# A change to a kernel

A Trainium2 kernel in raw Bass. Each change is traced through the code before it is run; then its result is given, and at the end why.

## The inputs

From the reference program:

~~~python
kernel_name = 'mk_xattn_ffn_d2_seqx_r2_b8a53c'
~~~

The reference program's inputs, by name, type and shape:

~~~text
x: float32 [16, 100, 512]
ctx_1024: float32 [16, 722, 512]
L0_xattn_Wq: float32 [1024, 512]
L0_xattn_bq: float32 [1024]
L0_xattn_Wk: float32 [1024, 512]
L0_xattn_bk: float32 [1024]
L0_xattn_Wv: float32 [1024, 512]
L0_xattn_bv: float32 [1024]
L0_xattn_Wo: float32 [512, 1024]
L0_xattn_bo: float32 [512]
L0_ffn_Wg: float32 [512, 8]
L0_ffn_W1: float32 [8, 512, 2048]
L0_ffn_b1: float32 [8, 2048]
L0_ffn_W2: float32 [8, 2048, 512]
L0_ffn_b2: float32 [8, 512]
L1_xattn_Wq: float32 [512, 512]
L1_xattn_bq: float32 [512]
L1_xattn_Wkv: float32 [512, 1024]
L1_xattn_bkv: float32 [1024]
L1_xattn_Wproj: float32 [512, 512]
L1_xattn_bproj: float32 [512]
L1_ffn_Wr: float32 [512, 8]
L1_ffn_br: float32 [8]
L1_ffn_W1: float32 [8, 512, 512]
L1_ffn_b1: float32 [8, 512]
L1_ffn_W2: float32 [8, 512, 512]
L1_ffn_b2: float32 [8, 512]
~~~

## The kernel

This version passes the check below. Parts that the changes do not touch are left out, as marked.

~~~python
from contextlib import ExitStack
import concourse.bass as bass
from concourse import mybir
import numpy as np
F32 = mybir.dt.float32
F32R = mybir.dt.float32r
F16 = mybir.dt.float16
BF16 = mybir.dt.bfloat16
I32 = mybir.dt.int32
U32 = mybir.dt.uint32
ALU = mybir.AluOpType
ACT = mybir.ActivationFunctionType
AX_X = mybir.AxisListType.X
P = 128
NB = 16
NQ = 100
NT = NB * NQ
NK = 722
D = 512
DC = D // P
KT = 6
KR = 121
NKP = KT * KR
KA = 362
KH = NK // 2
KPAD = 724
TW = 512
TT = TW // P
E = 8
REP = P // E
EPS = 1e-5
SLOT_MAX = 200
ROWS = NT + SLOT_MAX
TABLE_W = D + E
def f32(ap):
    return ap.bitcast(F32)
# ... lines 37 to 46 stand in the diff
        self.eng, self.sem, self.start, self.n = eng, sem, start, 0
    def step(self, ins):
        self.n += 1
        ins.then_inc(self.sem, 1)
    def wait(self):
        self.eng.wait_ge(self.sem, self.start + self.n)
    def link(self, ins):
        self.step(ins)
        self.wait()
def wait_first(eng, sem, value, passed):
    eng.wait_ge(sem, value)
    eng.sem_inc(passed, 1)
class Stage:
    def __init__(self, nc, ctx, tag):
        self.nc, self.ctx, self.tag = nc, ctx, tag
        self.sems = []
        ctx.callback(self.clear)
    def clear(self):
        if self.sems:
            self.nc.clear_and_free_semaphores(self.sems)
            self.nc.all_engine_barrier()
    def sb(self, name, shape, dt):
        return self.ctx.enter_context(self.nc.sbuf_tensor(f"{self.tag}_{name}", shape, dt))
    def ps(self, name, shape, dt=F32):
        return self.ctx.enter_context(self.nc.psum_tensor(f"{self.tag}_{name}", shape, dt))
    def sem(self, name):
        self.sems.append(self.nc.alloc_semaphore(f"{self.tag}_{name}"))
        return self.sems[-1]
def layernorm_stats(nc, dve, chain, x_all, bufs, var_ready, std_ready):
    stats, moments, veps, std, rstd, tmp = bufs
    for b in range(NB):
        ins = nc.vector.bn_stats(stats[:, b, :], x_all[:, b, :])
    chain.link(ins)
    for b in range(NB):
        ins = nc.vector.bn_aggr(moments[:, b, :], stats[:, b, :])
    chain.link(ins)
    nc.vector.tensor_scalar(veps[:], moments[:, :, 1], EPS, None, ALU.add).then_inc(var_ready, 1)
    dve.wait_ge(std_ready, 1)
    chain.link(nc.vector.reciprocal(rstd[:], std[:]))
    chain.link(nc.vector.tensor_tensor(tmp[:], rstd[:], rstd[:], ALU.mult))
    chain.link(nc.vector.tensor_tensor(tmp[:], tmp[:], veps[:], ALU.mult))
    chain.link(nc.vector.tensor_scalar(tmp[:], tmp[:], -0.5, 1.5, ALU.mult, ALU.add))
    chain.link(nc.vector.tensor_tensor(rstd[:], rstd[:], tmp[:], ALU.mult))
def layernorm_buffers(st):
    return (st.sb("stats", [NQ, NB, 6], F32), st.sb("moments", [NQ, NB, 2], F32), st.sb("veps", [NQ, NB], F32),
            st.sb("std", [NQ, NB], F32), st.sb("rstd", [NQ, NB], F32), st.sb("newton", [NQ, NB], F32))
def setup_stage(nc, ident):
    with ExitStack() as ctx:
        st = Stage(nc, ctx, "setup")
# ... lines 96 to 105 left out
def query_stage(nc, tag, ident, x_rows, wq_t, bq_cols, scale, queries):
    T = wq_t.shape[1] // P
    CG = 4
    NG = NB // CG
    with ExitStack() as ctx:
        st = Stage(nc, ctx, tag)
# ... lines 112 to 114 left out
        xt_hi = st.sb("xt_hi", [P, DC, NT], F32R)
        xt_lo = st.sb("xt_lo", [P, DC, NT], F32R)
        w_raw = st.sb("w_raw", [P, DC, T * P], F32)
        w_hi = st.sb("w_hi", [P, DC, T * P], F32R)
        w_lo = st.sb("w_lo", [P, DC, T * P], F32R)
        bias = st.sb("bias", [P, T], F32)
# ... lines 121 to 123 left out
        xp = [st.ps(f"xp{i}", [P, DC, P]) for i in range(2)]
        qp = [st.ps(f"qp{i}", [P, CG * NQ]) for i in range(4)]
# ... lines 126 to 128 left out
        w_hi_done, w_lo_done, bias_done = st.sem("w_hi_done"), st.sem("w_lo_done"), st.sem("bias_done")
        q_done, q_val_done, q_hi_done, q_lo_done = (st.sem(n) for n in ("q_done", "q_val_done", "q_hi_done", "q_lo_done"))
        q_stored = [st.sem(f"q_stored{i}") for i in range(2)]
        with nc.Block() as block:
            @block.sync
            def _(sp):
                sp.dma_start(x_all[:], x_rows.rearrange("(b p) d -> p b d", p=NQ)).then_inc(x_in, 16)
                sp.dma_start(w_raw[:], wq_t.rearrange("(c p) n -> p c n", p=P)).then_inc(w_in, 16)
                sp.dma_start(bias[:], bq_cols).then_inc(b_in, 16)
# ... lines 138 to 144 left out
            def _(pool):
                pool.wait_ge(w_in, 16)
                nc.gpsimd.tensor_copy(w_hi[:], w_raw[:]).then_inc(w_hi_done, 1)
                pool.wait_ge(w_hi_done, 1)
                nc.gpsimd.tensor_tensor(w_lo[:], w_raw[:], f32(w_hi[:]), ALU.subtract).then_inc(w_lo_done, 1)
            @block.vector
            def _(dve):
                def split_low(b):
                    dve.wait_ge(xt_hi_done, b + 1)
                    cols = slice(b * NQ, (b + 1) * NQ)
                    nc.vector.tensor_tensor(xt_lo[:, :, cols], xp[b % 2][:, :, 0:NQ], f32(xt_hi[:, :, cols]),
                                            ALU.subtract).then_inc(xt_lo_done, 1)
# ... lines 157 to 159 left out
                for b in range(NB):
                    nc.vector.tensor_scalar(x_all[:, b, :], x_all[:, b, :], moments[:, b, 0:1], rstd[:, b:b + 1],
                                            ALU.subtract, ALU.mult).then_inc(xn_ready, 1)
# ... lines 163 to 166 left out
                nc.vector.tensor_scalar(bias_s[:], bias[:], scale, None, ALU.mult).then_inc(bias_done, 1)
                with dve.Fori(0, NG) as g:
                    for t in range(T):
# ... lines 170 to 172 left out
                        val = q_val[:, t % 2].rearrange("p (b q) -> p b q", b=CG)
                        nc.vector.tensor_copy(q_out[:, t % 2, :, 0, :], val).then_inc(q_hi_done, 1)
                        dve.wait_ge(q_hi_done, n + 1)
                        nc.vector.tensor_tensor(q_out[:, t % 2, :, 1, :], val, f32(q_out[:, t % 2, :, 0, :]),
                                                ALU.subtract).then_inc(q_lo_done, 1)
            @block.scalar
            def _(act):
                act.wait_ge(var_ready, 1)
                nc.scalar.activation(std[:], veps[:], ACT.Sqrt).then_inc(std_ready, 1)
                for b in range(NB):
                    act.wait_ge(xt_done, b + 1)
                    nc.scalar.activation(xt_hi[:, :, b * NQ:(b + 1) * NQ], xp[b % 2][:, :, 0:NQ],
                                         ACT.Copy).then_inc(xt_hi_done, 1)
                act.wait_ge(bias_done, 1)
                with act.Fori(0, NG) as g:
                    for t in range(T):
                        n = g * T + t
                        act.wait_ge(q_done, n + 1)
                        if t >= 2:
                            act.wait_ge(q_lo_done, n - 1)
                        elif T >= 2:
                            act.wait_ge(q_lo_done, (g * T) * 1 + 0)
                        nc.scalar.activation(q_val[:, t % 2], qp[t % 4][:], ACT.Identity, bias=bias_s[:, t:t + 1],
                                             scale=scale).then_inc(q_val_done, 1)
            @block.tensor
            def _(pe):
                for b in range(NB):
                    pe.wait_ge(xn_ready, b + 1)
                    if b >= 2:
                        pe.wait_ge(xt_lo_done, b - 1)
                    for c in range(DC):
                        last = nc.tensor.transpose(xp[b % 2][:, c, 0:NQ], x_all[:, b, c * P:(c + 1) * P],
                                                   ident[0:NQ, 0:NQ])
                    last.then_inc(xt_done, 1)
                pe.wait_ge(xt_lo_done, NB)
                pe.wait_ge(w_lo_done, 1)
                with pe.Fori(0, NG) as g:
                    cols = bass.ds(g * (CG * NQ), CG * NQ)
                    for t in range(T):
                        if t >= 4:
                            pe.wait_ge(q_val_done, g * T + t - 3)
                        else:
                            pe.wait_ge(q_val_done, g * T)
                        product(nc, qp[t % 4][:], [
                            ((w_hi[:, c, t * P:(t + 1) * P], w_lo[:, c, t * P:(t + 1) * P]),
                             (xt_hi[:, c, cols], xt_lo[:, c, cols])) for c in range(DC)]).then_inc(q_done, 1)
def attention_pass(nc, tag, ident, first_tile, HP, ctx_t, wk_t, wv_t, bk_cols, bv_cols, queries, attended):
    HD = P // HP
# ... lines 221 to 233 stand in the diff
    def slot_count(b, u):
        return (b + 1) * UN + (order.index(u) - 1)
    def unit_count(b, u):
        return slot_count(b - u[3], u)
    def bank_free(b, u):
        n = order.index(u)
        before = [m for m in range(n) if m % BANKS == n % BANKS]
        if before:
            return slot_count(b, order[before[-1]])
        last = [m for m in range(UN) if m % BANKS == n % BANKS][-1]
        return slot_count(b, order[last]) - UN
    with ExitStack() as ctx:
        st = Stage(nc, ctx, tag)
        wk_hi, wk_lo, wv_hi, wv_lo = (st.sb(n, [P, DC, TW], F32R) for n in ("wk_hi", "wk_lo", "wv_hi", "wv_lo"))
        c_raw = st.sb("c_raw", [P, DC, NKP], F32)
        c_hi = st.sb("c_hi", [P, 2, DC, NKP], F32R)
        c_lo = st.sb("c_lo", [P, 2, DC, NKP], F32R)
        k_hi = st.sb("k_hi", [P, TT, KPAD], F32R)
        k_lo = st.sb("k_lo", [P, TT, KPAD], F32R)
        v_hi = st.sb("v_hi", [KR, 2, KT, TW], F32R)
        v_lo = st.sb("v_lo", [KR, 2, KT, TW], F32R)
        q_in = st.sb("q_in", [P, NH, 2, NQ], F32R)
        work = st.sb("work", [P, 4 * TW], F32)
        w_raw = work[:, :].rearrange("p (c n) -> p c n", c=DC)
        probs = work[0:NQ, 0:2 * NKP].rearrange("p (a n) -> p a n", a=2)
        pt_hi = st.sb("pt_hi", [KR, KT, HP, NQ], F32R)
        pt_lo = st.sb("pt_lo", [KR, KT, HP, NQ], F32R)
        o_t = st.sb("o_t", [P, 2, TT, NQ], F32)
        bk = st.sb("bk", [P, TT], F32)
        bv = st.sb("bv", [P, TT], F32)
        neg_max = st.sb("neg_max", [NQ, 2], F32)
# ... lines 265 to 271 stand in the diff
        b_in, zeroed = st.sem("b_in"), st.sem("zeroed")
        ctx_in, ctx_hi_done, ctx_split = st.sem("ctx_in"), st.sem("ctx_hi_done"), st.sem("ctx_split")
        unit_done, unit_hi, unit_lo = st.sem("unit_done"), st.sem("unit_hi"), st.sem("unit_lo")
        q_loaded = [st.sem(f"q_loaded{t}") for t in range(TT)]
        s_done, max_done, exp_done, inv_done, p_done = (st.sem(n) for n in ("s_done", "max_done", "exp_done", "inv_done", "p_done"))
        t_done, t_hi, t_lo = st.sem("t_done"), st.sem("t_hi"), st.sem("t_lo")
        pv_done, o_done = st.sem("pv_done"), st.sem("o_done")
        o_stored = [st.sem(f"o_stored{i}") for i in range(2)]
        passed = st.sem("passed")
        def head(b, k):
            return b * NH + k
        def group(b, t):
# ... lines 284 to 309 stand in the diff
                if s[0] == "turn" and out and out[-1][0] == "scores" and s[2] != out[-1][1]:
                    out.insert(len(out) - 1, s)
                else:
                    out.append(s)
            return out
        def batches(eng, program):
            with eng.Fori(0, NB // 2 - 1) as i:
                program(i * 2, 0, False)
                program(i * 2 + 1, 1, False)
            program(NB - 2, 0, False)
            program(NB - 1, 1, True)
        with nc.Block() as block:
            @block.sync
            def _(sp):
                def load_ctx(b):
                    sp.dma_start(c_raw[:], ctx_t[bass.ds(b, 1)].rearrange("o (c p) k -> p (o c) k", p=P)).then_inc(ctx_in, 16)
                def load_q(b, t):
                    for j in range(HP):
                        rows = slice(j * HD, (j + 1) * HD)
                        sp.dma_start(f32(q_in[rows, t * HP + j]),
                                     queries[rows, bass.ds(b, 1), first_tile + t].rearrange("p o a q -> p (o a) q")
                                     ).then_inc(q_loaded[t], 16)
                sp.dma_start(w_raw, wk_t.rearrange("(c p) n -> p c n", p=P)).then_inc(w_in, 16)
                load_ctx(0)
                sp.dma_start(bk[:], bk_cols).then_inc(b_in, 16)
                sp.dma_start(bv[:], bv_cols).then_inc(b_in, 16)
                sp.wait_ge(zeroed, 1)
                for t in range(TT):
                    load_q(0, t)
                sp.wait_ge(w_hi_done, 1)
                sp.wait_ge(w_lo_done, 1)
                sp.dma_start(w_raw, wv_t.rearrange("(c p) n -> p c n", p=P)).then_inc(w_in, 16)
                sp.wait_ge(ctx_split, 1)
                load_ctx(1)
                def program(b, par, last):
                    if not isinstance(b, int):
                        sp.wait_ge(ctx_split, b + 2)
                        load_ctx(b + 2)
                    if not last:
                        for t in range(TT):
                            sp.wait_ge(s_done, head(b, (t + 1) * HP - 1) + 1)
                            load_q(b + 1, t)
                    sp.wait_ge(o_done, group(b, TT - 1) + 1)
                    sp.dma_start(attended[:, bass.ds(b, 1), first_tile:first_tile + TT].rearrange("p o t q -> p (o t) q"),
                                 o_t[:, par]).then_inc(o_stored[par], 16)
                batches(sp, program)
                for par in range(2):
                    sp.wait_ge(o_stored[par], 16 * NB // 2)
            @block.gpsimd
            def _(pool):
                def split_ctx(b, par):
                    wait_first(pool, ctx_in, b * 16 + 16, passed)
# ... lines 362 to 368 stand in the diff
                        b = i * 2 + par
                        pool.wait_ge(unit_done, slot_count(b - 2, K(3, 1, 0)))
# ... lines 371 to 379 stand in the diff
                    if kind == "k":
                        lo, n = (0, KA) if half == 0 else (KA, NK - KA)
# ... lines 382 to 394 stand in the diff
                pe.wait_ge(ctx_split, 1)
                seen_v = False
                for n, u in enumerate(sorted((u for u in order if u[3]), key=order.index)):
                    if u[0] == "v" and not seen_v:
                        seen_v = True
                        pe.wait_ge(w_hi_done, 2)
                        pe.wait_ge(w_lo_done, 2)
                    free = bank_free(-1, u)
                    unit(-1, u, free if free > 0 else None)
                def program(b, par, last):
                    par_of[0] = par
                    for s in slots(b, par, last):
                        if s[0] == "scores":
                            k = s[1]
                            t = k // HP
                            g = head(b, k)
# ... lines 411 to 420 stand in the diff
                            g = head(s[1], s[2])
                            pe.wait_ge(p_done, g + 1)
                            pe.wait_ge(t_lo, g)
                            for j in range(KT):
                                mm = nc.tensor.transpose(tp[0:KR, j // 3, (j % 3) * NQ:(j % 3 + 1) * NQ],
# ... lines 426 to 435 stand in the diff
                            cols = slice(t * P, (t + 1) * P)
                            pe.wait_ge(t_lo, head(vb, (t + 1) * HP - 1) + 1)
                            if t == 0:
                                pe.wait_ge(unit_lo, unit_count(vb, V(5)))
                            pe.wait_ge(o_done, group(vb, t))
                            product(nc, pv[:, 0:HP * NQ], [
                                ((v_hi[:, vp, j, cols], v_lo[:, vp, j, cols]), (pt_hi[:, j], pt_lo[:, j]))
                                for j in range(KT)]).then_inc(pv_done, 1)
                batches(pe, program)
            @block.scalar
# ... lines 446 to 451 stand in the diff
                def unit(count, u, par):
                    kind, t, half, rel = u
                    act.wait_ge(unit_done, count)
                    if kind == "k":
                        lo, n = (0, KA) if half == 0 else (KA, NK - KA)
                        ins = nc.scalar.activation(k_hi[:, t, lo:lo + n], up[bank_of[u]][:, 0:n], ACT.Identity,
                                                   bias=bk[:, t:t + 1])
                    else:
                        ins = nc.scalar.activation(v_hi[:, (par + rel) % 2, t], up[bank_of[u]][0:KR, :], ACT.Copy)
                    ins.then_inc(unit_hi, 1)
                for u in order:
                    if u[3]:
                        unit(slot_count(-1, u), u, 1)
                def program(b, par, last):
                    steps = list(slots(b, par, last))
                    for s in reorder(steps):
                        if s[0] == "scores":
                            k = s[1]
# ... lines 470 to 476 stand in the diff
                            act.wait_ge(t_done, g + 1)
# ... lines 478 to 484 stand in the diff
            def _(dve):
# ... lines 486 to 494 stand in the diff
                def unit(count, u, par):
                    kind, t, half, rel = u
                    dve.wait_ge(unit_hi, count)
                    if kind == "k":
                        lo, n = (0, KA) if half == 0 else (KA, NK - KA)
                        ins = nc.vector.scalar_tensor_tensor(out=k_lo[:, t, lo:lo + n], in0=up[bank_of[u]][:, 0:n],
                                                             scalar=bk[:, t:t + 1], in1=f32(k_hi[:, t, lo:lo + n]),
                                                             op0=ALU.add, op1=ALU.subtract)
                    else:
                        vp = (par + rel) % 2
                        ins = nc.vector.tensor_tensor(v_lo[:, vp, t], up[bank_of[u]][0:KR, :], f32(v_hi[:, vp, t]),
                                                      ALU.subtract)
                    ins.then_inc(unit_lo, 1)
                for u in order:
                    if u[3]:
                        unit(slot_count(-1, u), u, 1)
                def normalise(b, k):
                    g = head(b, k)
                    dve.wait_ge(exp_done, g + 1)
                    nc.vector.reciprocal(row_inv[:, k % 2:k % 2 + 1], row_sum[:, k % 2:k % 2 + 1]).then_inc(inv_done, 1)
                    dve.wait_ge(inv_done, g + 1)
                    nc.vector.tensor_scalar(probs[:, k % 2, 0:NK], probs[:, k % 2, 0:NK], row_inv[:, k % 2:k % 2 + 1],
                                            None, ALU.mult).then_inc(p_done, 1)
                def program(b, par, last):
                    waiting = None
                    for s in slots(b, par, last):
                        if s[0] == "scores":
# ... lines 522 to 528 stand in the diff
                                normalise(b, k)
                                waiting = None
                        elif s[0] == "turn":
                            g = head(s[1], s[2])
                            dve.wait_ge(t_hi, g + 1)
                            h = s[2] % HP
                            nc.vector.tensor_tensor(pt_lo[:, :, h, :].rearrange("p (a j) q -> p a j q", a=2),
                                                    tp[0:KR, :, 0:3 * NQ].rearrange("p a (j q) -> p a j q", j=3),
                                                    f32(pt_hi[:, :, h, :]).rearrange("p (a j) q -> p a j q", a=2),
                                                    ALU.subtract).then_inc(t_lo, 1)
# ... lines 539 to 547 stand in the diff
                            if t == 0:
                                dve.wait_ge(o_stored[op], pair_of(vb, op) * 16)
                            for j in range(HP):
                                rows = slice(j * HD, (j + 1) * HD)
                                ins = nc.vector.tensor_scalar(o_t[rows, op, t, :], pv[rows, j * NQ:(j + 1) * NQ],
                                                              bv[rows, t:t + 1], None, ALU.add)
                            ins.then_inc(o_done, 1)
                def pair_of(b, par):
                    return pair[0]
                pair = [0]
                with dve.Fori(0, NB // 2 - 1) as i:
                    pair[0] = i
                    program(i * 2, 0, False)
                    program(i * 2 + 1, 1, False)
                pair[0] = NB // 2 - 1
                program(NB - 2, 0, False)
                program(NB - 1, 1, True)
def output_stage(nc, tag, ident, x_rows, wo_t, bo, attended, wg, bg_cols, acc, table, logits_t, logits, gated):
    T = wo_t.shape[0] // P
    CG = 4
    NG = NB // CG
    with ExitStack() as ctx:
        st = Stage(nc, ctx, tag)
        x_all = st.sb("x", [NQ, NB, D], F32)
        ln = layernorm_buffers(st)
        stats, moments, veps, std, rstd, _ = ln
        bo_all = st.sb("bo", [NQ, D], F32)
        zero = st.sb("zero", [NQ, TABLE_W], F32)
        g_raw = st.sb("g_raw", [P, DC, P], F32)
        g_hi = st.sb("g_hi", [P, DC, P], F32R)
        g_lo = st.sb("g_lo", [P, DC, P], F32R)
        bg = st.sb("bg", [P, 1], F32)
        step = st.sem("step")
        x_in, w_in, b_in, o_in = st.sem("x_in"), st.sem("w_in"), st.sem("b_in"), [st.sem(f"o_in{i}") for i in range(2)]
        x_done = st.sem("x_done")
        with ExitStack() as inner:
            it = Stage(nc, inner, tag + "a")
            w_raw = it.sb("w_raw", [P, T, D], F32)
            w_hi = it.sb("w_hi", [P, T, D], F32R)
            w_lo = it.sb("w_lo", [P, T, D], F32R)
            o_raw = it.sb("o_raw", [P, 2, T, NQ], F32)
            o_hi = it.sb("o_hi", [P, 2, T, NQ], F32R)
            o_lo = it.sb("o_lo", [P, 2, T, NQ], F32R)
            yp = [it.ps(f"yp{i}", [P, D]) for i in range(2)]
            w_hi_done, w_lo_done, g_hi_done, g_lo_done = (it.sem(n) for n in ("w_hi_done", "w_lo_done", "g_hi_done", "g_lo_done"))
            o_hi_done, o_lo_done, y_done, x_biased = (it.sem(n) for n in ("o_hi_done", "o_lo_done", "y_done", "x_biased"))
            with nc.Block() as block:
                @block.sync
                def _(sp):
                    sp.dma_start(w_raw[:], wo_t.rearrange("(t p) n -> p t n", p=P)).then_inc(w_in, 16)
# ... lines 598 to 608 left out
                def _(pool):
                    pool.wait_ge(w_in, 16)
                    nc.gpsimd.tensor_copy(w_hi[:], w_raw[:]).then_inc(w_hi_done, 1)
# ... lines 612 to 614 left out
                    nc.gpsimd.tensor_tensor(g_lo[:], g_raw[:], f32(g_hi[:]), ALU.subtract).then_inc(g_lo_done, 1)
                    pool.wait_ge(g_lo_done, 1)
                @block.scalar
                def _(act):
                    with act.Fori(0, NB // 2) as i:
                        for par in range(2):
                            act.wait_ge(o_in[par], i * 16 + 16)
                            act.wait_ge(y_done, i * 2)
                            nc.scalar.activation(o_hi[:, par], o_raw[:, par], ACT.Copy).then_inc(o_hi_done, 1)
                @block.vector
                def _(dve):
                    nc.vector.memset(zero[:], 0.0)
                    dve.wait_ge(w_hi_done, 1)
                    nc.vector.tensor_tensor(w_lo[:], w_raw[:], f32(w_hi[:]), ALU.subtract).then_inc(w_lo_done, 1)
# ... lines 629 to 638 left out
                    with dve.Fori(0, NB // 2) as i:
                        for par in range(2):
# ... lines 641 to 643 left out
                            nc.vector.tensor_tensor(o_lo[:, par], o_raw[:, par], f32(o_hi[:, par]),
                                                    ALU.subtract).then_inc(o_lo_done, 1)
# ... lines 646 to 649 left out
                def _(pe):
                    pe.wait_ge(w_hi_done, 1)
                    pe.wait_ge(w_lo_done, 1)
                    with pe.Fori(0, NB // 2) as i:
                        for par in range(2):
# ... lines 655 to 657 left out
                            product(nc, yp[par][0:NQ, :], [
                                ((o_hi[:, par, t], o_lo[:, par, t]), (w_hi[:, t], w_lo[:, t])) for t in range(T)
                            ]).then_inc(y_done, 1)
        with ExitStack() as inner:
            it = Stage(nc, inner, tag + "b")
            xn = it.sb("xn", [NQ, NB, D], F32)
            xt_hi = it.sb("xt_hi", [P, DC, NT], F32R)
            xt_lo = it.sb("xt_lo", [P, DC, NT], F32R)
            xp = [it.ps(f"xp{i}", [P, DC, P]) for i in range(2)]
            lp = [it.ps(f"lp{i}", [P, CG * NQ]) for i in range(2)]
            tp = it.ps("tp", [P, NB, E])
# ... lines 669 to 679 left out
            with nc.Block() as block:
# ... lines 681 to 695 left out
                def _(dve):
                    chain = Chain(dve, step)
                    layernorm_stats(nc, dve, chain, x_all, ln, var_ready, std_ready)
                    def split_low(b):
                        dve.wait_ge(xt_hi_done, b + 1)
                        cols = slice(b * NQ, (b + 1) * NQ)
                        nc.vector.tensor_tensor(xt_lo[:, :, cols], xp[b % 2][:, :, 0:NQ], f32(xt_hi[:, :, cols]),
                                                ALU.subtract).then_inc(xt_lo_done, 1)
                    for b in range(NB):
                        nc.vector.tensor_scalar(xn[:, b, :], x_all[:, b, :], moments[:, b, 0:1], rstd[:, b:b + 1],
                                                ALU.subtract, ALU.mult).then_inc(xn_ready, 1)
# ... lines 707 to 719 left out
                    if gated:
                        dve.wait_ge(lt_copied, 1)
                        chain.link(nc.vector.tensor_reduce(top[:], logits[:], AX_X, ALU.max))
                        nc.vector.tensor_tensor(soft[:], logits[:], top[:, :].unsqueeze(2).broadcast_to([NQ, NB, E]),
                                                ALU.subtract).then_inc(shifted, 1)
# ... lines 725 to 732 left out
                def _(act):
                    act.wait_ge(var_ready, 1)
                    nc.scalar.activation(std[:], veps[:], ACT.Sqrt).then_inc(std_ready, 1)
                    for b in range(NB):
                        act.wait_ge(xt_done, b + 1)
                        nc.scalar.activation(xt_hi[:, :, b * NQ:(b + 1) * NQ], xp[b % 2][:, :, 0:NQ],
                                             ACT.Copy).then_inc(xt_hi_done, 1)
                    if gated:
                        act.wait_ge(shifted, 1)
                        nc.scalar.activation(soft[:], soft[:], ACT.Exp).then_inc(soft_ready, 1)
# ... lines 743 to 746 left out
                def _(pe):
                    for b in range(NB):
# ... lines 749 to 751 left out
                        for c in range(DC):
# ... lines 753 to 755 left out
                    for g in range(NG):
# ... lines 757 to 760 left out
                        product(nc, lp[g % 2][:], [((g_hi[:, c], g_lo[:, c]), (xt_hi[:, c, cols], xt_lo[:, c, cols]))
                                                   for c in range(DC)]).then_inc(l_done, 1)
# ... lines 763 to 766 left out
def route_stage(nc, tag, ident, logits_t, logits, choose, slots, capacity, slot_rows):
    NS = slots // NQ
    EXP_ONES = 0x7F800000
    with ExitStack() as ctx:
        st = Stage(nc, ctx, tag)
# ... lines 772 to 779 left out
        count_ps = st.ps("count_ps", [P, NB, E])
        rows_ps = st.ps("rows_ps", [P, E * NS, 2])
# ... lines 782 to 788 left out
        if choose == "tokens":
# ... lines 790 to 793 left out
            part = st.sb("part", [P, 8], I32)
# ... lines 795 to 800 left out
            cut = st.sb("cut", [P, 2 * E], F32)
# ... lines 802 to 805 left out
            sum_ps = st.ps("sum_ps", [P, 8])
            cut_ps = st.ps("cut_ps", [P, 2 * E])
# ... lines 808 to 821 left out
        def search(dve, chain):
# ... lines 823 to 828 left out
            for j in range(8):
                ins = nc.vector.tensor_scalar(part[:, j:j + 1], lane[:], 28 - 4 * j, None, ALU.logical_shift_left)
# ... lines 831 to 843 left out
            for j in range(8):
                chain.link(nc.vector.tensor_tensor(cand[:, 0:1], prefix[:], part[:, j:j + 1], ALU.bitwise_or))
# ... lines 846 to 874 left out
        with nc.Block() as block:
# ... lines 876 to 897 left out
            def _(dve):
# ... lines 899 to 923 left out
                ps = rows_ps[0:NQ].rearrange("p (e s) c -> p e s c", e=E)
                dm = dummy[:, :].unsqueeze(1).broadcast_to([NQ, E, NS])
                chain.link(nc.vector.tensor_tensor(tmp2[:], ps[:, :, :, 1], dm, ALU.mult))
                chain.link(nc.vector.tensor_tensor(tmp3[:], dm, tmp2[:], ALU.subtract))
                chain.link(nc.vector.tensor_tensor(tmp2[:], ps[:, :, :, 0], tmp3[:], ALU.add))
# ... lines 929 to 950 left out
def ffn_stage(nc, tag, ident, table, acc, slot_rows, w1, b1_cols, w2, b2, slots, act_func):
    NS = slots // NQ
    FF = w1.shape[2]
    FQ = 4
    NQD = FF // (FQ * P)
    FT = FQ * NQD
    with ExitStack() as ctx:
        st = Stage(nc, ctx, tag)
        w1_raw = st.sb("w1_raw", [P, 2, DC, FQ * P], F32)
        w2_raw = st.sb("w2_raw", [P, 2, FQ, D], F32)
        w1_hi, w1_lo = st.sb("w1_hi", [P, 2, DC, FQ * P], F32R), st.sb("w1_lo", [P, 2, DC, FQ * P], F32R)
# ... lines 962 to 966 left out
        xe_hi = st.sb("xe_hi", [P, 2, DC, slots], F32R)
        xe_lo = st.sb("xe_lo", [P, 2, DC, slots], F32R)
# ... lines 969 to 972 left out
        yp = [st.ps(f"yp{s}", [P, D]) for s in range(NS)]
        hp = [st.ps(f"hp{i}", [P, slots]) for i in range(2)]
        xp = [st.ps(f"xp{i}", [P, DC, P]) for i in range(2)]
# ... lines 976 to 991 left out
        with nc.Block() as block:
# ... lines 993 to 1017 left out
            def _(pool):
# ... lines 1019 to 1026 left out
                def w2_low(n, par):
                    pool.wait_ge(w2_hi_d, n + 1)
                    nc.gpsimd.tensor_tensor(w2_lo[:, par], w2_raw[:, par], f32(w2_hi[:, par]), ALU.subtract).then_inc(w2_lo_d, 1)
# ... lines 1030 to 1045 left out
            def _(act):
                def x_high(e, par):
                    for s in range(NS):
                        act.wait_ge(x_turned, e * NS + s + 1)
                        nc.scalar.activation(xe_hi[:, par, :, s * NQ:(s + 1) * NQ], xp[s % 2][:, :, 0:NQ],
                                             ACT.Copy).then_inc(x_hi, 1)
                def w_high(par, uses):
                    act.wait_ge(w_in[par], uses * 32)
                    nc.scalar.activation(w1_hi[:, par], w1_raw[:, par], ACT.Copy).then_inc(w1_hi_d, 1)
                    nc.scalar.activation(w2_hi[:, par], w2_raw[:, par], ACT.Copy).then_inc(w2_hi_d, 1)
# ... lines 1056 to 1058 left out
                def program(e, ep, i, last):
                    for q in range(NQD):
                        u = ep * NQD + q
                        for f in range(FQ):
                            m = (e * NQD + q) * FQ + f
                            act.wait_ge(h_done, m + 1)
                            nc.scalar.activation(h_val[:, f % 2], hp[f % 2][:], act_func,
                                                 bias=b1[:, bass.ds(m, 1)]).then_inc(h_val_d, 1)
# ... lines 1067 to 1072 left out
            def _(dve):
                def x_low(e, par):
                    for s in range(NS):
                        dve.wait_ge(x_hi, e * NS + s + 1)
                        cols = slice(s * NQ, (s + 1) * NQ)
                        nc.vector.tensor_tensor(xe_lo[:, par, :, cols], xp[s % 2][:, :, 0:NQ], f32(xe_hi[:, par, :, cols]),
                                                ALU.subtract).then_inc(x_lo, 1)
                def w1_low(n, par):
                    dve.wait_ge(w1_hi_d, n + 1)
                    nc.vector.tensor_tensor(w1_lo[:, par], w1_raw[:, par], f32(w1_hi[:, par]), ALU.subtract).then_inc(w1_lo_d, 1)
                w1_low(0, 0)
                x_low(0, 0)
                def program(e, ep, i, last):
                    for q in range(NQD):
                        for f in range(FQ):
# ... lines 1088 to 1091 left out
                            nc.vector.tensor_tensor(h_lo[:, f % 2], h_val[:, f % 2], f32(h_hi[:, f % 2]),
                                                    ALU.subtract).then_inc(h_lo_d, 1)
# ... lines 1094 to 1108 left out
            def _(pe):
                def turn(e, par, gathers):
                    pe.wait_ge(gathered[par], gathers * (16 * NS))
                    for s in range(NS):
                        pe.wait_ge(x_lo, e * NS + max(s - 1, 0))
                        for c in range(DC):
# ... lines 1115 to 1117 left out
                turn(0, 0, 1)
                def program(e, ep, i, last):
                    def second(q, f):
                        m = (e * NQD + q) * FQ + f
                        par = (ep * NQD + q) % 2
                        first, final = q == 0 and f == 0, q == NQD - 1 and f == FQ - 1
# ... lines 1124 to 1126 left out
                        for s in range(NS):
                            if first:
# ... lines 1129 to 1131 left out
                            for k, (w, mv) in enumerate(ops):
                                mm = nc.tensor.matmul(yp[s][0:NQ, :], w, mv, start=(first and k == 0), stop=(final and k == 2))
                            if final:
# ... lines 1135 to 1137 left out
                    for q in range(NQD):
                        par = (ep * NQD + q) % 2
                        pe.wait_ge(w1_lo_d, e * NQD + q + 1)
                        for f in range(FQ):
                            cols = slice(f * P, (f + 1) * P)
                            product(nc, hp[f % 2][:], [
                                ((w1_hi[:, par, c, cols], w1_lo[:, par, c, cols]), (xe_hi[:, ep, c], xe_lo[:, ep, c]))
                                for c in range(DC)]).then_inc(h_done, 1)
# ... lines 1146 to 1148 left out
                        if q == NQD // 2 and ahead(ep, last):
                            turn(e + 1, 1 - ep, i + 1 + ep)
                    second(*before)
                experts(pe, program)
def final_stage(nc, acc, out_rows):
    with ExitStack() as ctx:
        st = Stage(nc, ctx, "final")
# ... lines 1156 to 1161 left out
def two_layers_kernel(nc, a, out):
    scratch = lambda name, shape, dt=F32: nc.dram_tensor(name, shape, dt).ap()
    with ExitStack() as ctx:
# ... lines 1165 to 1171 left out
        for layer in layers:
            n = layer["n"]
            T = layer["inner"] // P
# ... lines 1175 to 1234 left out
~~~

## The check

Each version is built for the chip and then run in the instruction-level simulator with its race detector on. The run must end, and the outputs must be finite and agree with the reference within bounds. A version can fail by a data race, a semaphore race, a deadlock, NaN or inf, wrong values, a read of memory that it has not written, or a refusal by the build. The simulator fills memory that was never written with NaN and refuses most reads of bytes that still belong to an earlier tile.

## Change 1, to the kernel above

~~~diff
--- before.py
+++ after.py
@@ -37,10 +37,10 @@
 def three_passes(hi_lo_w, hi_lo_m):
     (w_hi, w_lo), (m_hi, m_lo) = hi_lo_w, hi_lo_m
     return [(w_lo, m_hi), (w_hi, m_lo), (w_hi, m_hi)]
-def product(nc, out, chunks):
+def product(nc, out, chunks, first=True, final=True):
     todo = [p for c in chunks for p in three_passes(*c)]
     for n, (w, m) in enumerate(todo):
-        last = nc.tensor.matmul(out, w, m, start=(n == 0), stop=(n == len(todo) - 1))
+        last = nc.tensor.matmul(out, w, m, start=(first and n == 0), stop=(final and n == len(todo) - 1))
     return last
 class Chain:
     def __init__(self, eng, sem, start=0):
@@ -221,13 +221,16 @@
     NH = TT * HP
     K = lambda t, h, rel: ("k", t, h, rel)
     V = lambda j: ("v", j, 0, 1)
+    TURN = "turn"
     if NH == 8:
         plan = [[K(3, 0, 0), K(3, 1, 0)], [V(0)], [K(0, 0, 1), K(0, 1, 1)], [V(1), V(2)],
-                [K(1, 0, 1), K(1, 1, 1)], [V(3)], [K(2, 0, 1), K(2, 1, 1)], [V(4), V(5)]]
+                [K(1, 0, 1), K(1, 1, 1)], [V(3)], [K(2, 0, 1), K(2, 1, 1)], [V(4), TURN, V(5)]]
     else:
-        plan = [[K(3, 0, 0)], [K(3, 1, 0)], [V(0)], [V(1)], [K(0, 0, 1)], [K(0, 1, 1)], [V(2)], [],
-                [K(1, 0, 1)], [K(1, 1, 1)], [V(3)], [V(4)], [K(2, 0, 1)], [K(2, 1, 1)], [], [V(5)]]
-    order = [u for slot in plan for u in slot]
+        plan = [[K(3, 0, 0)], [K(3, 1, 0)], [V(0)], [("a", V(1))],
+                [K(0, 0, 1)], [K(0, 1, 1)], [("b", V(1)), ("a", V(2))], [("b", V(2))],
+                [K(1, 0, 1)], [K(1, 1, 1)], [V(3)], [("a", V(4))],
+                [K(2, 0, 1)], [K(2, 1, 1)], [("b", V(4))], [("a", V(5)), TURN, ("b", V(5))]]
+    order = [u[1] if u[0] == "b" else u for slot in plan for u in slot if u != TURN and u[0] != "a"]
     UN = len(order)
     BANKS = 3
     bank_of = {u: n % BANKS for n, u in enumerate(order)}
@@ -265,7 +268,8 @@
         row_sum = st.sb("row_sum", [NQ, 2], F32)
         row_inv = st.sb("row_inv", [NQ, 2], F32)
         sc = st.ps("sc", [P, 2, 512])
-        up = [st.ps(f"up{i}", [P, 512]) for i in range(BANKS)]
+        up_all = st.ps("up", [P, BANKS, 512])
+        up = [up_all[:, i] for i in range(BANKS)]
         tp = st.ps("tp", [P, 2, 512])
         pv = st.ps("pv", [P, 512])
         w_in, w_hi_done, w_lo_done = st.sem("w_in"), st.sem("w_hi_done"), st.sem("w_lo_done")
@@ -284,26 +288,28 @@
             return b * TT + t
         def slots(b, par, last):
             for k in range(NH):
-                units = [u for u in plan[k] if not (last and u[3])]
                 tail = par == 1 and k == NH - 1
                 yield ("scores", k)
                 if k > 0:
                     yield ("turn", b, k - 1)
                 elif par == 1:
                     yield ("turn", b - 1, NH - 1)
-                if tail and len(units) > 1:
-                    yield ("unit", units[0])
-                    units = units[1:]
-                elif not tail:
-                    for u in units:
-                        yield ("unit", u)
+                for u in plan[k]:
+                    if u == TURN:
+                        if tail:
+                            yield ("turn", b, NH - 1)
+                    elif u[0] in "ab":
+                        if not (last and u[1][3]):
+                            yield ("unit", u[1], u[0])
+                    elif not (last and u[3]):
+                        yield ("unit", u, "ab")
                 if k % HP == 0 and (k > 0 or par == 1):
                     yield ("values", b if k else b - 1, (k // HP - 1) % TT)
                 if tail:
-                    for u in units:
-                        yield ("unit", u)
-                    yield ("turn", b, NH - 1)
                     yield ("values", b, TT - 1)
+        first_odd = next(k for k in range(1, NH, 2) if any(K(3, 1, 0) in slot for slot in plan[:k]))
+        def scores_at(k, last):
+            return up_all[:, 0:2] if last and k % 2 and k >= first_odd else sc
         def reorder(steps):
             out = []
             for s in steps:
@@ -362,7 +368,6 @@
                     nc.gpsimd.tensor_copy(c_hi[:, par], c_raw[:]).then_inc(ctx_hi_done, 1)
                     pool.wait_ge(ctx_hi_done, b + 1)
                     nc.gpsimd.tensor_tensor(c_lo[:, par], c_raw[:], f32(c_hi[:, par]), ALU.subtract).then_inc(ctx_split, 1)
-                split_ctx(0, 0)
                 split_ctx(1, 1)
                 with pool.Fori(1, NB // 2) as i:
                     for par in range(2):
@@ -371,9 +376,10 @@
                         split_ctx(b, par)
             @block.tensor
             def _(pe):
-                def unit(b, u, wait_bank=None):
+                def unit(b, u, wait_bank=None, part="ab"):
                     kind, t, half, rel = u
                     par = (par_of[0] + rel) % 2
+                    chunks = {"ab": range(DC), "a": range(DC // 2), "b": range(DC // 2, DC)}[part]
                     if wait_bank is not None:
                         pe.wait_ge(unit_lo, wait_bank)
                     out = up[bank_of[u]]
@@ -382,13 +388,14 @@
                         w = slice(t * P, (t + 1) * P)
                         last = product(nc, out[:, 0:n], [
                             ((wk_hi[:, c, w], wk_lo[:, c, w]), (c_hi[:, par, c, lo:lo + n], c_lo[:, par, c, lo:lo + n]))
-                            for c in range(DC)])
+                            for c in chunks])
                     else:
                         r = slice(t * KR, (t + 1) * KR)
                         last = product(nc, out[0:KR, :], [
                             ((c_hi[:, par, c, r], c_lo[:, par, c, r]), (wv_hi[:, c, :], wv_lo[:, c, :]))
-                            for c in range(DC)])
-                    last.then_inc(unit_done, 1)
+                            for c in chunks], first="a" in part, final="b" in part)
+                    if "b" in part:
+                        last.then_inc(unit_done, 1)
                 par_of = [1]
                 pe.wait_ge(w_hi_done, 1)
                 pe.wait_ge(w_lo_done, 1)
@@ -411,10 +418,13 @@
                             if k % HP == 0:
                                 pe.wait_ge(q_loaded[t], (b + 1) * 16 * HP)
                                 pe.wait_ge(unit_lo, unit_count(b, K(t, 1, 0 if t == 3 else 1)))
-                            pe.wait_ge(exp_done, g)
+                            if last and k == first_odd:
+                                pe.wait_ge(unit_lo, slot_count(b, K(3, 1, 0)))
+                            else:
+                                pe.wait_ge(exp_done, g - 1 if last and k > first_odd else g)
                             for half in range(2):
                                 keys = slice(half * KH, half * KH + KA)
-                                last_mm = product(nc, sc[0:NQ, half, 0:KA], [
+                                last_mm = product(nc, scores_at(k, last)[0:NQ, half, 0:KA], [
                                     ((q_in[:, k, 0], q_in[:, k, 1]), (k_hi[:, t, keys], k_lo[:, t, keys]))])
                             last_mm.then_inc(s_done, 1)
                         elif s[0] == "turn":
@@ -426,10 +436,10 @@
                                                          probs[:, s[2] % 2, j * KR:(j + 1) * KR], ident[0:NQ, 0:NQ])
                             mm.then_inc(t_done, 1)
                         elif s[0] == "unit":
-                            u = s[1]
+                            u, part = s[1:]
                             if u[0] == "v" and u[1] == 0 or u == K(0, 0, 1):
                                 pe.wait_ge(ctx_split, b + 2)
-                            unit(b, u, bank_free(b, u))
+                            unit(b, u, bank_free(b, u) if "a" in part else None, part)
                         else:
                             _, vb, t = s
                             vp = par if vb is b else 1 - par
@@ -446,6 +456,8 @@
             def _(act):
                 act.wait_ge(w_in, 16)
                 nc.scalar.activation(wk_hi[:], w_raw, ACT.Copy).then_inc(w_hi_done, 1)
+                act.wait_ge(ctx_in, 16)
+                nc.scalar.activation(c_hi[:, 0], c_raw[:], ACT.Copy).then_inc(ctx_hi_done, 1)
                 act.wait_ge(w_in, 32)
                 nc.scalar.activation(wv_hi[:], w_raw, ACT.Copy).then_inc(w_hi_done, 1)
                 act.wait_ge(b_in, 32)
@@ -470,7 +482,7 @@
                             g = head(b, k)
                             act.wait_ge(max_done, g + 1)
                             nc.scalar.activation(probs[:, k % 2, 0:NK].rearrange("p (a n) -> p a n", a=2),
-                                                 sc[0:NQ, :, 0:KH], ACT.Exp, bias=neg_max[:, k % 2:k % 2 + 1],
+                                                 scores_at(k, last)[0:NQ, :, 0:KH], ACT.Exp, bias=neg_max[:, k % 2:k % 2 + 1],
                                                  accum_out=row_sum[:, k % 2:k % 2 + 1]).then_inc(exp_done, 1)
                         elif s[0] == "turn":
                             g = head(s[1], s[2])
@@ -478,7 +490,7 @@
                             nc.scalar.activation(pt_hi[:, :, s[2] % HP, :].rearrange("p (a j) q -> p a j q", a=2),
                                                  tp[0:KR, :, 0:3 * NQ].rearrange("p a (j q) -> p a j q", j=3),
                                                  ACT.Copy).then_inc(t_hi, 1)
-                        elif s[0] == "unit":
+                        elif s[0] == "unit" and "b" in s[2]:
                             unit(slot_count(b, s[1]), s[1], par)
                 batches(act, program)
             @block.vector
@@ -486,9 +498,12 @@
                 nc.vector.memset(f32(q_in[:]), 0.0)
                 nc.vector.memset(f32(k_hi[:, :, NK:KPAD]), 0.0)
                 nc.vector.memset(f32(k_lo[:, :, NK:KPAD]), 0.0).then_inc(zeroed, 1)
-                for n, (hi, lo) in enumerate(((wk_hi, wk_lo), (wv_hi, wv_lo))):
-                    dve.wait_ge(w_hi_done, n + 1)
-                    nc.vector.tensor_tensor(lo[:], w_raw, f32(hi[:]), ALU.subtract).then_inc(w_lo_done, 1)
+                dve.wait_ge(w_hi_done, 1)
+                nc.vector.tensor_tensor(wk_lo[:], w_raw, f32(wk_hi[:]), ALU.subtract).then_inc(w_lo_done, 1)
+                dve.wait_ge(ctx_hi_done, 1)
+                nc.vector.tensor_tensor(c_lo[:, 0], c_raw[:], f32(c_hi[:, 0]), ALU.subtract).then_inc(ctx_split, 1)
+                dve.wait_ge(w_hi_done, 2)
+                nc.vector.tensor_tensor(wv_lo[:], w_raw, f32(wv_hi[:]), ALU.subtract).then_inc(w_lo_done, 1)
                 dve.wait_ge(w_lo_done, 2)
                 nc.vector.memset(probs[:, :, NK:NKP], 0.0).then_inc(zeroed, 1)
                 dve.wait_ge(b_in, 32)
@@ -522,7 +537,7 @@
                             k = s[1]
                             g = head(b, k)
                             dve.wait_ge(s_done, g + 1)
-                            nc.vector.tensor_reduce(neg_max[:, k % 2:k % 2 + 1], sc[0:NQ, :, 0:KH],
+                            nc.vector.tensor_reduce(neg_max[:, k % 2:k % 2 + 1], scores_at(k, last)[0:NQ, :, 0:KH],
                                                     mybir.AxisListType.XY, ALU.max, negate=True).then_inc(max_done, 1)
                             waiting = k
                             if k == 0 and par == 0:
@@ -539,9 +554,9 @@
                             if waiting is not None:
                                 normalise(b, waiting)
                                 waiting = None
-                        elif s[0] == "unit":
+                        elif s[0] == "unit" and "b" in s[2]:
                             unit(slot_count(b, s[1]), s[1], par)
-                        else:
+                        elif s[0] == "values":
                             _, vb, t = s
                             op = par if vb is b else 1 - par
                             dve.wait_ge(pv_done, group(vb, t) + 1)
~~~

### Trace

1. Diff in order.
- `product` gains `first`/`final`, driving start/stop.
- `plan` gains TURN and "a"/"b" halves; `order` is rebuilt, so `bank_of`, `slot_count` and `bank_free` change.
- `up` becomes three slices of one PSUM tensor `up_all`.
- `slots` yields three-element units and places the tail turn by TURN; `first_odd` and `scores_at` are new.
- Pool loses `split_ctx(0, 0)`; ACT writes `c_hi[:, 0]` and DVE writes `c_lo[:, 0]`.
- PE `unit` takes `part`; the last batch's score waits change.
- ACT exp and DVE reduce read `scores_at`; their unit branches filter on "b".

2. PSUM space and operands. `sc` takes 2 banks, `up_all` [P,3,512] fp32 takes 3, `tp` 2, `pv` 1: 8 of 8, as before. `up[i]` is one 2 KiB bank. `scores_at(...)[0:NQ, half, 0:KA]` writes 362 fp32 in one bank per half. ACT and DVE may read PSUM, and the reduce has a single PSUM input.

3. Context 0 split. Does someone write `c_hi[:, 0]` and `c_lo[:, 0]` before PE reads them? ACT waits `ctx_in` 16, copies, and increments `ctx_hi_done` to 1; DVE waits 1, subtracts, and increments `ctx_split` to 1; PE waits `ctx_split` 1. The order holds.

4. Can `ctx_hi_done` be met by the wrong increment, now that ACT and Pool both raise it? Pool's first increment follows `ctx_in` 32. That needs `load_ctx(1)`, which SP issues after `ctx_split` 1, which follows DVE's passed wait. So ACT's is always the first, and Pool's wait for b+1=2 is met by its own. `ctx_in` 16 is unambiguous for the same reason, and `c_raw` is overwritten only after both its readers finished. `ctx_split` goes 1 (DVE), then 2 (Pool).

5. Does the start-up cycle? SP loads wk, context 0 and biases, waits `zeroed` 1 (DVE's first memsets), then `w_hi_done` 1 and `w_lo_done` 1, then loads wv. ACT: wk_hi, c_hi, then `w_in` 32. DVE: wk_lo, c_lo, then `w_hi_done` 2. The wv load needs only wk_lo, and the context load was issued earlier, so there is no cycle. The overwrite of `w_raw` still follows both wk reads.

6. Order with NH=16 (HP=4): K300, K310, V0, K001, K011, V1, V2, K101, K111, V3, K201, K211, V4, V5, so UN=14. Banks: 0,1,2,0,1,2,0,1,2,0,1,2,0,1. The 12 preliminary units run in this order; batch 0's K300 has count 14+0-1=13, which agrees. For b=15, K310 gives 16*14+0=224=12+15*14+2.

7. Does another unit enter a half-done bank? V1 "a" in slot 3 opens bank 2; before its "b" in slot 6 only K001 (bank 0) and K011 (bank 1) run. V2 opens bank 0 in slot 6 and closes in 7. V4 opens bank 0 in slot 11; K201 and K211 use 1 and 2 until slot 14. V5 uses bank 1 in slot 15, with only a transpose to `tp` between. The Trainium skill's PSUM page says a first matmul clears bits only over its own bank and written quadrants, so the partial sums survive. Part "a" starts with `start` true, "b" with false, and each takes two of four chunks: 6+6=12 matmuls.

8. Waits for halves. "a" waits `unit_lo` for the previous user of the bank: V1 for V0, V4 for V3, both already issued, so no self-wait. `unit_done` rises only on "b"; ACT and DVE skip pure "a" entries, so counts stay in `order`. V1 "a" reads next-batch context after V0's `ctx_split` wait in slot 2. Pool's release on K310 of the batch owning that context still follows every V reader.

9. Are V and K targets still free? A par-1 batch reads the previous batch's `v_hi` slot for values(b-1, 3) in slot 0; V0 comes in slot 2 (slot 1 for NH=8), and its `unit_done` follows those matmuls. K001 in slot 4 follows scores 0..3; K201 in slot 12 follows scores 8..11. Both close by PE program order, MATMULs completing in order as the Trainium skill's TensorE page states.

10. Tail, NH=8, par 1, k=7: scores 7, turn 6, V4, turn 7, V5, values 3. Is head 7 normalised before turn 7? DVE reduces 7, does turn 6 low, then normalises 7, then V4 low, then turn 7 low. ACT reorders to turn 6, exp 7, V4, turn 7. PE turn 7 waits for `p_done`, which depends on none of the later PE work. In the last batch the units vanish; `reorder` sees s[2]=7 equal to the scores index and appends turn 7 after exp 7. For NH=16, outside the last batch, the "a" V5 entry separates them on ACT, also harmless. `pt_hi` index 1 was last read by values(b,2) at k=6, before PE's turn 7.

11. `first_odd`: NH=8 gives 1 (K310 in plan[0]); NH=16 gives 3, since plan[:1] lacks K310 and plan[:3] has it. In the last batch every unit with rel 1 is dropped. Score `first_odd` waits `unit_lo` 224, meaning DVE and, before it, ACT finished all reads of `up`. DVE and ACT do K310 before they need that score, so no deadlock.

12. Score reuse, NH=8, b=15, g=120+k. k=0 waits `exp_done` 120 and uses `sc`. k=1 uses `up` banks 0,1. k=2 waits 121: exp of head 120 is done, `sc` free. k=3 waits 122: head 121 done, `up` free. k=7 waits 126: head 125 done. For NH=16, k=1 and 2 use `sc` with the full wait; k=4 waits g-1, covering k=2. Each reduce precedes its exp through `max_done`.

13. Does looser pacing break the two-slot side buffers? `neg_max[k%2]` is rewritten after `s_done` k, which implies exp k-2 is done; for k=1 the wait at k=0 already covered head 119, and for NH=16 k=3 the wait at k=2 covers k=1. `probs[k%2]` is rewritten by exp k after `max_done` k; PE's turn k-2 precedes scores k. `row_sum[k%2]` was read by normalise k-2, before DVE's reduce k. All closed.

14. PSUM collisions in the last batch: DVE may reduce head k while ACT exps k-1, and these sit in different bank pairs. When k+1 is `first_odd` or later, PE writes k+1 into the other pair from k, having waited for k-1; before that it uses `sc` with the full wait. No bank has two engines at once.

15. Forecast: no fault found. The riskiest new access is the last batch's odd scores in `up_all[:, 0:2]`; it is closed by `unit_lo` at `slot_count(b, K(3, 1, 0))` and by `exp_done` at g-1. The remaining risk lies in unseen lines.

Verdict before the run: it passes the check (chance of passing: 90 in 100).

### Result

The version passed the check.

## Why change 1 passed

A near version deadlocked:

~~~text
DeadlockException: Deadlock detected!
simulate(): machine quiescent with 41 timeline(s) still parked — deadlock:
  core 0 I-12236: parked on SemWait { wait: SyncWait { sync_type: semaphore, id: 124, ant_name: Some("a10_o_done"), wait_mode: sem_ge_imm, wait_value: Some(64), wait_reg: None }, receive_overhead_ns: 0 }
  core 0 I-14182: parked on SemWait { wait: SyncWait { sync_type: semaphore, id: 110, ant_name: Some("a10_unit_lo"), wait_mode: sem_ge_imm, wait_value: Some(224), wait_reg: None }, receive_overhead_ns: 29 }
[cut]
~~~

From that version to this one:

~~~diff
--- before.py
+++ after.py
@@ -308,6 +308,7 @@
                 if tail:
                     yield ("values", b, TT - 1)
+        first_odd = next(k for k in range(1, NH, 2) if any(K(3, 1, 0) in slot for slot in plan[:k]))
         def scores_at(k, last):
-            return up_all[:, 0:2] if last and k % 2 else sc
+            return up_all[:, 0:2] if last and k % 2 and k >= first_odd else sc
         def reorder(steps):
             out = []
@@ -418,8 +419,8 @@
                                 pe.wait_ge(q_loaded[t], (b + 1) * 16 * HP)
                                 pe.wait_ge(unit_lo, unit_count(b, K(t, 1, 0 if t == 3 else 1)))
-                            if last and k == 1:
+                            if last and k == first_odd:
                                 pe.wait_ge(unit_lo, slot_count(b, K(3, 1, 0)))
                             else:
-                                pe.wait_ge(exp_done, g - 1 if last and k > 1 else g)
+                                pe.wait_ge(exp_done, g - 1 if last and k > first_odd else g)
                             for half in range(2):
                                 keys = slice(half * KH, half * KH + KA)
~~~

In the last batch, odd scores move from `sc` into `up_all[:, 0:2]`, banks that the units also use. The riskiest place is the first such score, because its wait must name the last unit in those banks and that unit must already be issued on PE.

The near version waited at `k == 1`. With NH = 16, `K(3, 1, 0)` stands in `plan[1]`, and `slots` yields `("scores", k)` before the units of `plan[k]`. PE therefore waited for `unit_lo` at `slot_count(15, K(3, 1, 0))` = 16*14 + 0 = 224 before issuing the unit that brings that increment. The message shows `a10_unit_lo` parked at 224. `a10_o_done` at 64 fits SP's last wait on `o_done`, `group(15, 3) + 1`, and is likely a consequence. The message prints neither the engines nor NH. With NH = 8 the unit stands in `plan[0]`, so `k == 1` would have been safe.

`first_odd` searches `plan[:k]`, so it gives 3 for NH = 16 and 1 for NH = 8. Head 1 of the 16-head form stays in `sc` with the full `exp_done` wait, and so does head 2. From head 4 on, `g - 1` guards the same bank pair two heads back. The deciding rule comes from the code: one engine's stream cannot wait for an increment that only its own later instruction leads to.

The trace in hindsight. Step 11 decided it: `plan[:1]` lacks `K(3, 1, 0)` for NH = 16 and `plan[:3]` has it, so the 224 wait comes after the unit's issue. Step 6 had the count right: 12 + 15*14 + 2 = 224. Steps 12 and 13 correctly close reuse of the score banks and of `neg_max`, `row_sum` and `probs`. The pass settles, for the simulator, the doubt left in step 15 about unseen lines; it does not settle chip behaviour, which was not run.

To carry over. When a wait is added so that an engine can reuse another task's banks, check for every plan variant that the awaited unit is issued on that engine before the wait, since a count that is right can still be asked for one slot too early.
